# A change to a kernel

A Trainium2 kernel in Tile for eight cores. Each change is traced through the code before it is run; then its result is given, and at the end why.

## The inputs

From the reference program:

~~~python
kernel_name = 'mk_flamingo_gated_d1_seqx_r8_91030b'
~~~

The reference program's inputs, by name, type and shape, before any split over the cores:

~~~text
x: bfloat16 [16, 256, 128]
ctx_512: bfloat16 [16, 1601, 64]
g_xattn: bfloat16 [1]
g_ffn: bfloat16 [1]
L0_xattn_Wk: bfloat16 [128, 128]
L0_xattn_bk: bfloat16 [128]
L0_xattn_Wq: bfloat16 [128, 128]
L0_xattn_bq: bfloat16 [128]
L0_xattn_Wv: bfloat16 [128, 128]
L0_xattn_bv: bfloat16 [128]
L0_xattn_Wck: bfloat16 [64, 128]
L0_xattn_bck: bfloat16 [128]
L0_xattn_Wcq: bfloat16 [128, 128]
L0_xattn_bcq: bfloat16 [128]
L0_xattn_Wcv: bfloat16 [64, 128]
L0_xattn_bcv: bfloat16 [128]
L0_xattn_Wp: bfloat16 [128, 128]
L0_xattn_bp: bfloat16 [128]
L0_ffn_rw1: bfloat16 [128, 512]
L0_ffn_rb1: bfloat16 [512]
L0_ffn_rw2: bfloat16 [512, 8]
L0_ffn_rb2: bfloat16 [8]
L0_ffn_w1: bfloat16 [8, 128, 512]
L0_ffn_b1: bfloat16 [8, 512]
L0_ffn_w2: bfloat16 [8, 512, 128]
L0_ffn_b2: bfloat16 [8, 128]
~~~

## The kernel

This version passes the check below.

~~~python
import contextlib
from collections import deque
import concourse.bass as bass
import concourse.tile as tile
from concourse import mybir
BF = mybir.dt.bfloat16
F32 = mybir.dt.float32
I32 = mybir.dt.int32
ALU = mybir.AluOpType
ACT = mybir.ActivationFunctionType
AX = mybir.AxisListType
PSUM = bass.MemoryType.PSUM
MESH = ("core_a", "core_b", "hbm")
H, D, C, T = 16, 8, 128, 256
NB = 2
UB = 12
LAG = 2
SC = 1.0 / (8.0 ** 0.5)
def input_shard_spec():
    return {"x": (MESH, None, None), "ctx_512": (MESH, None, None)}
def kernel(tc, ins, outs):
    nc = tc.nc
    out = outs[0]
    V, S, G, PE, SP = nc.vector, nc.scalar, nc.gpsimd, nc.tensor, nc.sync
    with contextlib.ExitStack() as st:
        cp = st.enter_context(tc.tile_pool(name="const", bufs=1))
        wk = st.enter_context(tc.tile_pool(name="work", bufs=2))
        pp = st.enter_context(tc.tile_pool(name="probs", bufs=8))
        hp = st.enter_context(tc.tile_pool(name="hp", bufs=6))
        pa = st.enter_context(tc.tile_pool(name="pa", bufs=1, space=PSUM))
        banks = {nm: pa.tile([128, 512], F32, name=nm) for nm in ("acc", "bg")}
        slots = {"acc": (3, 144), "bg": (1, 512)}
        ps_stack = contextlib.ExitStack()
        ps = ps_stack.enter_context(tc.tile_pool(name="ps", bufs=2, space=PSUM))
        def sc_tile(name):
            return ps.tile([128, UB, 128], F32, name=name, tag="sc")
        def carve(bank, shape, dt, slot=0):
            w = slots[bank][1]
            lo = slot * w
            cols = 1
            for d in shape[1:]:
                cols *= d
            ap = banks[bank][0:shape[0], lo:lo + w]
            if dt != F32:
                ap = ap.bitcast(dt)
            ap = ap[:, 0:cols]
            if len(shape) == 3:
                ap = ap.rearrange("p (a b) -> p a b", b=shape[2])
            elif len(shape) == 4:
                ap = ap.rearrange("p (a b c) -> p a b c", b=shape[2], c=shape[3])
            return ap
        def bg_tile(shape, dt, name):
            return carve("bg", shape, dt)
        def acc_tile(shape, dt, slot):
            return carve("acc", shape, dt, slot)
        x_sb = cp.tile([128, 4, C], BF, name="x_sb")
        x_v = ins["x"][:].rearrange("b s c -> (b s) c").rearrange("(t p) c -> p t c", p=128)
        ctx = [cp.tile([128, 13, 64], BF, name=f"ctx{b}") for b in range(NB)]
        Wckv = cp.tile([128, 2, 256], BF, name="Wckv")
        def load_ctx(b, eng):
            eng.dma_start(out=ctx[b][:, 0:12, :], in_=ins["ctx_512"][b, 0:1536, :].rearrange("(p k) c -> p k c", k=12))
        def load_ctx_tail(b, eng):
            eng.dma_start(out=ctx[b][0:65, 12, :], in_=ins["ctx_512"][b, 1536:1601, :])
        def load_w(nm, eng, rows=128, cols=128):
            t = cp.tile([rows, cols], BF, name="w_" + nm)
            eng.dma_start(out=t[:], in_=ins[nm][:, :])
            return t
        def load_col(nm, eng):
            t = cp.tile([128, 1], BF, name="c_" + nm)
            eng.dma_start(out=t[:], in_=ins[nm][:].unsqueeze(1))
            return t
        SP.dma_start(out=x_sb[:, 0, :], in_=x_v[:, 0, :])
        load_ctx(0, SP)
        warm = cp.tile([128, 1], F32, name="warm")
        V.memset(warm[:], 0.0)
        S.activation(out=warm[:], in_=warm[:], func=ACT.Exp)
        for hf in range(2):
            S.dma_start(out=Wckv[64 * hf:64 * hf + 64, hf, 0:128], in_=ins["L0_xattn_Wck"][:, :])
            V.memset(Wckv[64 - 64 * hf:128 - 64 * hf, hf, :], 0.0)
        Wcq = load_w("L0_xattn_Wcq", SP)
        bck = load_col("L0_xattn_bck", SP)
        bcq = load_col("L0_xattn_bcq", SP)
        load_ctx_tail(0, SP)
        for hf in range(2):
            SP.dma_start(out=Wckv[64 * hf:64 * hf + 64, hf, 128:256], in_=ins["L0_xattn_Wcv"][:, :])
        SP.dma_start(out=x_sb[:, 1:4, :], in_=x_v[:, 1:4, :])
        Wq = load_w("L0_xattn_Wq", SP)
        bq = load_col("L0_xattn_bq", SP)
        Wk = load_w("L0_xattn_Wk", SP)
        bk = load_col("L0_xattn_bk", SP)
        Wv = load_w("L0_xattn_Wv", SP)
        load_ctx(1, SP)
        load_ctx_tail(1, SP)
        Wp = load_w("L0_xattn_Wp", SP)
        bv = load_col("L0_xattn_bv", SP)
        bcv = load_col("L0_xattn_bcv", SP)
        g2 = cp.tile([128, 2], BF, name="g2")
        SP.dma_start(out=g2[:, 0:1], in_=ins["g_xattn"][:].unsqueeze(0).broadcast_to([128, 1]))
        SP.dma_start(out=g2[:, 1:2], in_=ins["g_ffn"][:].unsqueeze(0).broadcast_to([128, 1]))
        bp = cp.tile([1, 128], BF, name="bp")
        SP.dma_start(out=bp[:], in_=ins["L0_xattn_bp"][:].unsqueeze(0))
        rb2 = cp.tile([1, 8], BF, name="rb2")
        SP.dma_start(out=rb2[:], in_=ins["L0_ffn_rb2"][:].unsqueeze(0))
        b2 = cp.tile([8, 128], BF, name="b2")
        SP.dma_start(out=b2[:], in_=ins["L0_ffn_b2"][:, :])
        w1raw = cp.tile([128, 9, 512], BF, name="w1raw")
        w127 = cp.tile([128, 9, 512], BF, name="w127")
        SP.dma_start(out=w1raw[:, 8, :], in_=ins["L0_ffn_rw1"][:, :])
        SP.dma_start(out=w127[:, 8, :], in_=ins["L0_ffn_rw1"][127:128, :].broadcast_to([128, 512]))
        SP.dma_start(out=w1raw[:, 0:8, :], in_=ins["L0_ffn_w1"][:].rearrange("e c h -> c e h"))
        SP.dma_start(out=w127[:, 0:8, :], in_=ins["L0_ffn_w1"][:].rearrange("e c h -> c e h")[127:128].broadcast_to([128, 8, 512]))
        w2 = cp.tile([128, 8, 4, C], BF, name="w2")
        for e in range(8):
            SP.dma_start(out=w2[:, e], in_=ins["L0_ffn_w2"][e].rearrange("(k p) c -> p k c", p=128))
        rw2 = cp.tile([128, 4, 8], BF, name="rw2")
        SP.dma_start(out=rw2[:], in_=ins["L0_ffn_rw2"][:].rearrange("(k p) e -> p k e", p=128))
        hmask = cp.tile([128, H], F32, name="hmask")
        G.memset(hmask[:], 1.0)
        G.affine_select(out=hmask[:], in_=hmask[:], pattern=[[-8, H]], compare_op=ALU.is_ge, fill=0.0, base=0, channel_multiplier=1)
        G.affine_select(out=hmask[:], in_=hmask[:], pattern=[[8, H]], compare_op=ALU.is_ge, fill=0.0, base=7, channel_multiplier=-1)
        hm = cp.tile([128, H, 128], BF, name="hm")
        for h0 in range(0, H, 8):
            S.copy(out=hm[:, h0:h0 + 8, :], in_=hmask[:, h0:h0 + 8].unsqueeze(2).broadcast_to([128, 8, 128]))
        ident = cp.tile([128, 128], BF, name="ident")
        V.memset(ident[:], 1.0)
        G.affine_select(out=ident[:], in_=ident[:], pattern=[[-1, 128]], compare_op=ALU.is_equal, fill=0.0, base=0, channel_multiplier=1)
        zer = cp.tile([128, 512], BF, name="zer")
        V.memset(zer[:], 0.0)
        ones1 = cp.tile([1, 128], BF, name="ones1")
        G.memset(ones1[:], 1.0)
        twos1 = cp.tile([1, 128], BF, name="twos1")
        G.memset(twos1[:], 2.0)
        v9c = [cp.tile([128, 12, H, 9], BF, name=f"v9c{b}") for b in range(NB)]
        v9s = cp.tile([128, 4, H, 9], BF, name="v9s")
        v9t = [cp.tile([128, 8, 2, 9], BF, name=f"v9t{b}") for b in range(NB)]
        v9l = [cp.tile([16, H, 9], BF, name=f"v9l{b}") for b in range(NB)]
        G.memset(v9c[0][:, :, :, 8:9], 1.0)
        for b in range(NB):
            G.memset(v9t[b][:], 0.0)
            for u in range(2):
                G.memset(v9t[b][64 * u:64 * u + 64, :, u, 8:9], 1.0)
        G.memset(v9s[:, :, :, 8:9], 1.0)
        G.memset(v9c[1][:, :, :, 8:9], 1.0)
        def layer_norm(src, dst, n, tagp):
            mv = wk.tile([128, n, 2], F32, name=tagp + "mv", tag="mv")
            for t in range(n):
                sts = wk.tile([128, 6], F32, name=tagp + "st", tag="st")
                V.bn_stats(out=sts[:], in_=src(t))
                V.bn_aggr(out=mv[:, t, :], in_=sts[:])
            var = wk.tile([128, n], F32, name=tagp + "var", tag="var")
            V.tensor_scalar(out=var[:], in0=mv[:, :, 1], scalar1=1e-5, scalar2=None, op0=ALU.add)
            y = wk.tile([128, n], F32, name=tagp + "y", tag="y")
            V.tensor_scalar(out=y[:].bitcast(I32), in0=var[:].bitcast(I32), scalar1=1, scalar2=None, op0=ALU.logical_shift_right)
            V.tensor_scalar(out=y[:].bitcast(I32), in0=y[:].bitcast(I32), scalar1=-1, scalar2=0x5F3759DF, op0=ALU.mult, op1=ALU.add)
            tmp = wk.tile([128, n], F32, name=tagp + "tmp", tag="tmp")
            for _ in range(2):
                V.tensor_mul(out=tmp[:], in0=y[:], in1=y[:])
                V.scalar_tensor_tensor(out=tmp[:], in0=tmp[:], scalar=-0.5, in1=var[:], op0=ALU.mult, op1=ALU.mult)
                V.scalar_tensor_tensor(out=y[:], in0=tmp[:], scalar=1.5, in1=y[:], op0=ALU.add, op1=ALU.mult)
            for t in range(n):
                V.tensor_scalar(out=dst(t), in0=src(t), scalar1=mv[:, t, 0:1], scalar2=y[:, t:t + 1], op0=ALU.subtract, op1=ALU.mult)
        xn = cp.tile([128, 4, C], BF, name="xn")
        xT = cp.tile([128, 512], BF, name="xT")
        bias_f = {}
        def fcol(nm, col):
            t = cp.tile([128, 1], F32, name="f_" + nm)
            V.tensor_copy(out=t[:], in_=col[:])
            bias_f[nm] = t
        kT = cp.tile([128, 512], BF, name="kT")
        qT = cp.tile([128, 512], BF, name="qT")
        cqT = cp.tile([128, 512], BF, name="cqT")
        cqbd = [cp.tile([128, H, 128], BF, name=f"cqbd{t}") for t in range(4)]
        qbd = [cp.tile([128, H, 128], BF, name=f"qbd{t}") for t in range(4)]
        def transpose_x(t0, n):
            p = bg_tile([128, n * 128], BF, "ptx")
            for t in range(t0, t0 + n):
                PE.transpose(out=p[:, (t - t0) * 128:(t - t0 + 1) * 128], in_=xn[:, t, :], identity=ident[:])
            V.tensor_copy(out=xT[:, t0 * 128:(t0 + n) * 128], in_=p)
        def proj(W, bias, dst, lo, n):
            p = bg_tile([128, 512], F32, "pproj")
            PE.matmul(p[:, 0:n], W[:], xT[:, lo:lo + n], start=True, stop=True)
            V.tensor_scalar(out=dst[:, lo:lo + n], in0=p[:, 0:n], scalar1=bias_f[bias][:], scalar2=None, op0=ALU.add)
        def blockdiag(dst, src, t, h0, n):
            V.tensor_tensor(out=dst[t][:, h0:h0 + n, :], in0=src[:, t * 128:(t + 1) * 128].unsqueeze(1).broadcast_to([128, n, 128]), in1=hm[:, h0:h0 + n, :], op=ALU.mult)
        def vproj():
            p = bg_tile([128, 4, 128], F32, "pv")
            for t in range(4):
                PE.matmul(p[:, t, :], xT[:, t * 128:(t + 1) * 128], Wv[:], start=True, stop=True)
            V.tensor_copy(out=v9s[:, :, :, 0:8], in_=p.rearrange("p t (h d) -> p t h d", d=8))
        cT = [cp.tile([128, 7, 128], BF, name=f"cT{b}") for b in range(NB)]
        ckT = [cp.tile([128, 1601], BF, name=f"ckT{b}") for b in range(NB)]
        klbd = [cp.tile([128, H], BF, name=f"klbd{b}") for b in range(NB)]
        Pm = [cp.tile([16, 256], BF, name=f"Pm{b}") for b in range(NB)]
        def copy(eng, out, in_):
            if eng is S:
                S.copy(out=out, in_=in_)
            else:
                eng.tensor_copy(out=out, in_=in_)
        def ctx_tr(b, pt, eng):
            for m in range(6):
                PE.transpose(out=pt[:, m, :], in_=ctx[b][:, 2 * m:2 * m + 2, :].rearrange("p k c -> p (k c)"), identity=ident[:])
            if b:
                PE.transpose(out=pt[0:64, 6, 0:65], in_=ctx[b][0:65, 12, :], identity=ident[0:65, 0:65])
            copy(eng, cT[b][:, 0:6, :], pt[:, 0:6, :])
            if b:
                copy(eng, cT[b][0:64, 6, 0:65], pt[0:64, 6, 0:65])
        def ctx_k(b, lo, hi, p, eng):
            a = lo
            while a < hi:
                hf, m = divmod(a, 6)
                w = min(4, hi - a, 6 - m)
                PE.matmul(p[:, (a - lo) * 128:(a - lo + w) * 128], Wckv[:, hf, 0:128], cT[b][:, m:m + w, :], start=True, stop=True)
                a += w
            o = ckT[b][:, lo * 128:hi * 128]
            if eng is S:
                S.activation(out=o, in_=p[:, 0:(hi - lo) * 128], func=ACT.Identity, bias=bias_f["bck"][:])
            else:
                V.tensor_scalar(out=o, in0=p[:, 0:(hi - lo) * 128], scalar1=bias_f["bck"][:], scalar2=None, op0=ALU.add)
        def ctx_v(b, j0):
            p = bg_tile([128, 4, 128], F32, "pcv")
            for j in range(j0, j0 + 4):
                hf, m = divmod(j, 6)
                PE.matmul(p[:, j - j0, :], cT[b][:, m, :], Wckv[:, hf, 128:256], start=True, stop=True)
            V.tensor_copy(out=v9c[b][:, j0:j0 + 4, :, 0:8], in_=p.rearrange("p j (h d) -> p j h d", d=8))
        def ctx_tr_tail(b):
            pt = bg_tile([128, 128], BF, "ptt")
            PE.transpose(out=pt[0:64, 0:65], in_=ctx[b][0:65, 12, :], identity=ident[0:65, 0:65])
            V.tensor_copy(out=cT[b][0:64, 6, 0:65], in_=pt[0:64, 0:65])
        def ctx_tail(b):
            cl = wk.tile([64, 16], BF, name="cl", tag="cl")
            V.tensor_copy(out=cl[:], in_=cT[b][0:64, 6, 64:65].broadcast_to([64, 16]))
            p = bg_tile([128, 512], F32, "ptail")
            PE.matmul(p[:, 0:65], Wckv[0:64, 0, 0:128], cT[b][0:64, 6, 0:65], start=True, stop=True)
            for hf in range(2):
                PE.matmul(p[64 * hf:64 * hf + 64, 128:256], cT[b][0:64, 6, 0:64], Wckv[0:64, 0, 128:256], start=True, stop=True)
            PE.matmul(p[0:16, 256:384], cl[:], Wckv[0:64, 0, 128:256], start=True, stop=True)
            V.tensor_scalar(out=ckT[b][:, 1536:1601], in0=p[:, 0:65], scalar1=bias_f["bck"][:], scalar2=None, op0=ALU.add)
            for u in range(2):
                V.tensor_copy(out=v9t[b][64 * u:64 * u + 64, :, u, 0:8], in_=p[64 * u:64 * u + 64, 128 + 64 * u:192 + 64 * u].rearrange("p (h d) -> p h d", d=8))
            V.tensor_tensor(out=v9l[b][:, :, 0:8], in0=p[0:16, 256:384].rearrange("p (h d) -> p h d", d=8), in1=ident[0:16, 0:16].unsqueeze(2).broadcast_to([16, H, 8]), op=ALU.mult)
            V.tensor_copy(out=v9l[b][:, :, 8], in_=ident[0:16, 0:16])
            klf = wk.tile([128, 1], F32, name="klf", tag="klf")
            V.tensor_copy(out=klf[:], in_=ckT[b][:, 1600:1601])
            V.tensor_scalar(out=klbd[b][:], in0=hmask[:], scalar1=klf[:], scalar2=None, op0=ALU.mult)
        def mini(b):
            p = bg_tile([16, 256], F32, "pmini")
            PE.matmul(p[:], klbd[b][:], cqT[:, b * T:(b + 1) * T], start=True, stop=True)
            S.activation(out=Pm[b][:], in_=p[:], func=ACT.Exp, scale=SC)
        tg = cp.tile([128, 2], F32, name="tg")
        def gates():
            S.activation(out=tg[:], in_=g2[:], func=ACT.Tanh)
            V.tensor_scalar(out=htf[:], in0=tg[:, 1:2], scalar1=0.5, scalar2=None, op0=ALU.mult)
        w1p = cp.tile([128, 9, 512], BF, name="w1p")
        def prep_w1():
            for e in (8, 0, 1, 2, 3, 4, 5, 6, 7):
                G.tensor_sub(out=w1p[:, e, :], in0=w1raw[:, e, :], in1=w127[:, e, :])
            SP.dma_start(out=w1p[127:128, 8, :], in_=ins["L0_ffn_rb1"][:].unsqueeze(0))
            SP.dma_start(out=w1p[127:128, 0:8, :], in_=ins["L0_ffn_b1"][:, :].unsqueeze(0))
        crow = cp.tile([1, 128], BF, name="crow")
        def prep_crow():
            bs = cp.tile([128, 1], BF, name="bs")
            V.tensor_add(out=bs[:], in0=bv[:], in1=bcv[:])
            p = bg_tile([1, 128], F32, "pcr")
            PE.matmul(p[:], bs[:], Wp[:], start=True, stop=True)
            V.tensor_add(out=crow[:], in0=p[:], in1=bp[:])
        x2 = cp.tile([128, 4, C], F32, name="x2")
        xn2 = cp.tile([128, 4, C], BF, name="xn2")
        x2T = [cp.tile([128, 128], BF, name=f"x2T{t}") for t in range(4)]
        ysc = {}
        def normalise(t, kind, acc):
            rec = wk.tile([128, H], F32, name="rec", tag="rec")
            V.reciprocal(out=rec[:], in_=acc[:, :, 8])
            y = wk.tile([128, H, 8], F32, name="y" + kind, tag="y" + kind)
            V.tensor_mul(out=y[:], in0=acc[:, :, 0:8], in1=rec[:].unsqueeze(2).broadcast_to([128, H, 8]))
            ysc[t, kind] = y
            if t < 3:
                V.memset(acc, 0.0)
        def chain(t):
            st_ = {}
            def a():
                y = wk.tile([128, C], BF, name="yb", tag="yb")
                V.tensor_add(out=y[:], in0=ysc[t, "c"][:].rearrange("p h d -> p (h d)"), in1=ysc[t, "s"][:].rearrange("p h d -> p (h d)"))
                st_["y"] = y
            def b():
                pt = bg_tile([128, 128], BF, "pty")
                PE.transpose(out=pt, in_=st_["y"][:], identity=ident[:])
                yT = wk.tile([128, 128], BF, name="yT", tag="yT")
                V.tensor_copy(out=yT[:], in_=pt)
                st_["yT"] = yT
            def c():
                po = bg_tile([128, 128], F32, "po")
                PE.matmul(po, st_["yT"][:], Wp[:], start=True, stop=False)
                PE.matmul(po, ones1[:], crow[:], start=False, stop=True)
                V.scalar_tensor_tensor(out=x2[:, t, :], in0=po, scalar=tg[:, 0:1], in1=x_sb[:, t, :], op0=ALU.mult, op1=ALU.add)
                layer_norm(lambda _: x2[:, t, :], lambda _: xn2[:, t, :], 1, f"ln2{t}")
                V.memset(xn2[:, t, 127:128], 1.0)
            def d():
                p2 = bg_tile([128, 128], BF, "pt2")
                PE.transpose(out=p2, in_=xn2[:, t, :], identity=ident[:])
                V.tensor_copy(out=x2T[t][:], in_=p2)
            return [lambda: [a(), b()], c, d]
        out_sb = cp.tile([128, 4, C], BF, name="out_sb")
        oacc = cp.tile([128, 4, C], F32, name="oacc")
        we = cp.tile([128, 4, 8], F32, name="we")
        htf = cp.tile([128, 1], F32, name="htf")
        def router(t, h, half):
            r = {}
            def a():
                pl = bg_tile([128, 8], F32, "pl")
                for k in range(4):
                    PE.matmul(pl, h()[:, k, :], rw2[:, k, :], start=(k == 0), stop=False)
                PE.matmul(pl, ones1[:] if half == 1.0 else twos1[:], rb2[:], start=False, stop=True)
                lg = wk.tile([128, 8], F32, name="lg", tag="lg")
                V.tensor_copy(out=lg[:], in_=pl)
                mx = wk.tile([128, 8], F32, name="mx", tag="mx")
                V.max(out=mx[:], in_=lg[:])
                dd = wk.tile([128, 1], F32, name="dd", tag="dd")
                V.tensor_sub(out=dd[:], in0=mx[:, 0:1], in1=mx[:, 1:2])
                r.update(lg=lg, mx=mx, dd=dd)
            def b():
                th = wk.tile([128, 1], F32, name="th", tag="th")
                S.activation(out=th[:], in_=r["dd"][:], func=ACT.Tanh, scale=0.5 * half)
                thf = wk.tile([128, 1], F32, name="thf", tag="thf")
                V.tensor_scalar(out=thf[:], in0=th[:], scalar1=tg[:, 1:2], scalar2=None, op0=ALU.mult)
                p2f = wk.tile([128, 1], F32, name="p2f", tag="p2f")
                V.tensor_scalar(out=p2f[:], in0=thf[:], scalar1=-0.5, scalar2=htf[:], op0=ALU.mult, op1=ALU.add)
                wa = wk.tile([128, 8], F32, name="wa", tag="wa")
                wb = wk.tile([128, 8], F32, name="wb", tag="wb")
                V.tensor_scalar(out=wa[:], in0=r["lg"][:], scalar1=r["mx"][:, 1:2], scalar2=p2f[:], op0=ALU.is_ge, op1=ALU.mult)
                V.tensor_scalar(out=wb[:], in0=r["lg"][:], scalar1=r["mx"][:, 0:1], scalar2=thf[:], op0=ALU.is_ge, op1=ALU.mult)
                web = wk.tile([128, 8], BF, name="web", tag="web")
                V.tensor_add(out=web[:], in0=wa[:], in1=wb[:])
                if half == 1.0:
                    V.tensor_add(out=we[:, t, :], in0=wa[:], in1=wb[:])
                else:
                    V.tensor_add(out=wa[:], in0=wa[:], in1=wb[:])
                    V.tensor_scalar(out=we[:, t, :], in0=wa[:], scalar1=half, scalar2=None, op0=ALU.mult)
                r["web"] = web
            def c():
                pw = bg_tile([8, 128], BF, "pw")
                PE.transpose(out=pw, in_=r["web"][:], identity=ident[:])
                weT = wk.tile([8, 128], BF, name="weT", tag="weT")
                V.tensor_copy(out=weT[:], in_=pw)
                r["weT"] = weT
            def d():
                pq = bg_tile([128, 128], F32, "pq")
                PE.matmul(pq, r["weT"][:], b2[:], start=True, stop=True)
                V.tensor_add(out=oacc[:, t, :], in0=pq, in1=x2[:, t, :])
            return [a, b, c, d]
        def ffn_early(t):
            hs = {}
            ph = {}
            po_ap = acc_tile([128, 128], F32, 2)
            def hidden(e):
                p = bg_tile([128, 4, 128], F32, "phe")
                for k in range(4):
                    PE.matmul(p[:, k, :], w1p[:, e, k * 128:(k + 1) * 128], x2T[t][:], start=True, stop=True)
                ph[e] = p
            def act(e):
                hs[e] = hp.tile([128, 4, 128], BF, name="hse", tag="hse")
                th = hp.tile([128, 4, 128], BF, name="tht", tag="tht")
                S.activation(out=th[:], in_=ph[e], func=ACT.Tanh, scale=0.5)
                V.scalar_tensor_tensor(out=hs[e][:], in0=th[:], scalar=1.0, in1=ph[e], op0=ALU.add, op1=ALU.mult)
            def outm(e):
                for k in range(4):
                    PE.matmul(po_ap, hs[e][:, k, :], w2[:, e, k, :], start=False, stop=False, skip_group_check=True)
            def stt(e):
                dst = oacc if e < 7 else out_sb
                V.scalar_tensor_tensor(out=dst[:, t, :], in0=po_ap, scalar=we[:, t, e:e + 1], in1=oacc[:, t, :], op0=ALU.mult, op1=ALU.add)
                V.memset(po_ap, 0.0)
            ra, rb, rc, rd = router(t, lambda: hs[8], 0.5)
            def start():
                while f"chain{t}" not in done:
                    side.popleft()()
            groups = [[start], [lambda: hidden(8), lambda: act(8)],
                      [ra], [rb], [rc], [rd],
                      [lambda: hidden(0), lambda: act(0)]]
            for e in range(1, 8):
                groups.append([lambda e=e: [outm(e - 1), hidden(e)], lambda e=e: [act(e), stt(e - 1)]])
            groups.append([lambda: outm(7)])
            groups.append([lambda: stt(7)])
            if t == 1:
                groups.append([lambda: gather(0, 2)])
            return groups
        out_v = out[:].rearrange("b s c -> (b s) c").rearrange("(r t p) c -> p r t c", r=8, p=128)
        def gather(t0, n):
            every = cp.tile([128, 8, n * C], BF, name=f"every{t0}")
            with tc.collective(replica_groups=[list(range(8))], shared_outs=[every[:]], sems=1) as cc:
                (recv,) = cc.sems
                cc.remote_dma_broadcast_einops(every[:], out_sb[:, t0:t0 + n, :].rearrange("p t c -> p (t c)"), remote_sem=recv, repeat="R p f -> S p R f")
                cc.wait_inc(recv, 16, acquire=[every[:]])
            for t in range(n):
                SP.dma_start(out=out_v[:, :, t0 + t, :], in_=every[:, :, t * C:(t + 1) * C])
        bgq = deque()
        cur = deque()
        side = deque()
        done = set()
        clock = {"side": 0}
        def add(fn, *args, label=None, w=1):
            bgq.append([(fn, args, label, w)])
        def add_group(fns):
            bgq.append([(f, (), None, 1) for f in fns])
        def step():
            if not cur:
                if not bgq:
                    return 1
                cur.extend(bgq.popleft())
            fn, args, label, w = cur.popleft()
            fn(*args)
            if label:
                done.add(label)
            return w
        def pump():
            for _ in range(2):
                if step():
                    break
            clock["side"] += 1
            if side and not cur and clock["side"] >= 2:
                side.popleft()()
                clock["side"] = 0
        def flush():
            while cur or bgq or side:
                while cur:
                    step()
                if side:
                    side.popleft()()
                step()
        def need(label):
            while label not in done:
                step()
        def keep_warm(n, src):
            for _ in range(n):
                PE.matmul(banks["acc"][:], zer[:, 0:128], src, start=True, stop=True, skip_group_check=True)
        ms = contextlib.ExitStack()
        ms.enter_context(tc.manual_schedule(engines={mybir.EngineType.PE, mybir.EngineType.Activation, mybir.EngineType.DVE}))
        keep_warm(8, zer[:])
        layer_norm(lambda _: x_sb[:, 0, :], lambda _: xn[:, 0, :], 1, "ln1a")
        ctx_tr(0, ps.tile([128, 6, 128], BF, name="pt0", tag="sc"), S)
        keep_warm(2, ctx[0][:, 0:8, :])
        fcol("bck", bck)
        transpose_x(0, 1)
        keep_warm(2, ctx[0][:, 0:8, :])
        ctx_k(0, 0, 6, ps.tile([128, 768], F32, name="pk0", tag="sc"), S)
        fcol("bcq", bcq)
        proj(Wcq, "bcq", cqT, 0, 128)
        keep_warm(2, cT[0][:, 0:4, :])
        for h0 in range(0, 16, 4):
            blockdiag(cqbd, cqT, 0, h0, 4)
        def bgk():
            return bg_tile([128, 512], F32, "pkh")
        add(ctx_v, 0, 0)
        add(lambda: ctx_k(0, 6, 10, bgk(), V))
        add(ctx_v, 0, 4)
        add(lambda: ctx_k(0, 10, 12, bgk(), V))
        add(ctx_v, 0, 8, label="ctx0")
        add(lambda: layer_norm(lambda t: x_sb[:, 1 + t, :], lambda t: xn[:, 1 + t, :], 3, "ln1b"), w=0)
        add(ctx_tr_tail, 0)
        add(transpose_x, 1, 3)
        add(ctx_tail, 0)
        add(proj, Wcq, "bcq", cqT, 128, 384, label="tail0")
        add(lambda: [fcol("bq", bq), fcol("bk", bk)], w=0)
        add(proj, Wk, "bk", kT, 0, 512)
        add(proj, Wq, "bq", qT, 0, 512)
        add(vproj)
        add(mini, 0, label="mini0")
        for h0 in range(0, 16, 8):
            add(blockdiag, qbd, qT, 0, h0, 8, label="self0" if h0 else None, w=0)
        for h0 in range(0, 16, 8):
            add(blockdiag, qbd, qT, 1, h0, 8, label="self1" if h0 else None, w=0)
        for h0 in range(0, 16, 8):
            add(blockdiag, cqbd, cqT, 1, h0, 8, label="cross1" if h0 else None, w=0)
        add(gates, w=0)
        add(prep_crow, label="crow")
        add(lambda: ctx_tr(1, bg_tile([128, 7, 128], BF, "ptb"), V))
        add(lambda: ctx_k(1, 0, 4, bgk(), V))
        add(ctx_v, 1, 0)
        add(lambda: ctx_k(1, 4, 8, bgk(), V))
        add(ctx_v, 1, 4)
        add(lambda: ctx_k(1, 8, 12, bgk(), V))
        add(ctx_v, 1, 8)
        add(ctx_tail, 1, label="tail1")
        add(mini, 1, label="mini1")
        for t in (2, 3):
            for nm, dst, src in (("self", qbd, qT), ("cross", cqbd, cqT)):
                for h0 in range(0, 16, 8):
                    add(blockdiag, dst, src, t, h0, 8, label=f"{nm}{t}" if h0 else None, w=0)
        add(prep_w1, w=0)
        done.add("cross0")
        blocks = []
        for t in range(4):
            sl = ([(t, "s0", 0, h) for h in range(H)] if t % 2 else []) + [(t, "sd", 0, h) for h in range(H)]
            cl = [(t, "c", j, h) for j in range(12) for h in range(H)] + [(t, "x", 0, h) for h in range(8)]
            blocks += cl + sl if t == 0 else sl + cl
        left = {}
        for t, kind, j, h in blocks:
            k = (t, "s" if kind[0] == "s" else "c")
            left[k] = left.get(k, 0) + 1
        accs = {}
        def get_acc(t, k):
            if (t, k) not in accs:
                acc = acc_tile([128, H, 9], F32, 0 if k == "c" else (1 if t else 2))
                accs[t, k] = acc
            return accs[t, k]
        def scores(unit):
            s = sc_tile("s")
            i = 0
            while i < len(unit):
                t, kind, j, h = unit[i]
                b = t // 2
                n = 1
                while i + n < len(unit) and (i + n) % 4 and unit[i + n] == (t, kind, j, h + n):
                    n += 1
                if kind == "c":
                    need(f"cross{t}")
                    PE.matmul(s[:, i:i + n, :], ckT[b][:, j * 128:j * 128 + 128], cqbd[t][:, h:h + n, :], start=True, stop=True)
                elif kind == "x":
                    need(f"tail{b}")
                    for u in range(2):
                        PE.matmul(s[64 * u:64 * u + 64, i:i + n, :], ckT[b][:, 1536:1600], cqbd[t][:, 8 * u + h:8 * u + h + n, :], start=True, stop=True)
                else:
                    need(f"self{t}")
                    k0 = b * T if kind == "s0" else t * 128
                    PE.matmul(s[:, i:i + n, :], kT[:, k0:k0 + 128], qbd[t][:, h:h + n, :], start=True, stop=True)
                i += n
            return s
        def mask(unit, P):
            i = 0
            while i < len(unit):
                n = 1
                if unit[i][1] == "sd":
                    while i + n < len(unit) and unit[i + n][1] == "sd":
                        n += 1
                    G.affine_select(out=P[:, i:i + n, :], in_=P[:, i:i + n, :], pattern=[[0, n], [1, 128]], compare_op=ALU.is_ge, fill=0.0, base=0, channel_multiplier=-1)
                i += n
        def pvs(unit, P):
            for i, (t, kind, j, h) in enumerate(unit):
                b = t // 2
                k = "s" if kind[0] == "s" else "c"
                acc = get_acc(t, k)
                if kind == "c":
                    PE.matmul(acc[:, h, :], P[:, i, :], v9c[b][:, j, h, :], start=False, stop=False, skip_group_check=True)
                elif kind == "x":
                    if h == 0:
                        need(f"mini{b}")
                        PE.matmul(acc.rearrange("p h d -> p (h d)"), Pm[b][:, (t % 2) * 128:(t % 2) * 128 + 128], v9l[b][:].rearrange("p h d -> p (h d)"), start=False, stop=False, skip_group_check=True)
                    PE.matmul(acc.rearrange("p (u h) d -> p u h d", u=2)[:, :, h, :], P[:, i, :], v9t[b][:, h], start=False, stop=False, skip_group_check=True)
                else:
                    kt = 2 * b if kind == "s0" else t
                    PE.matmul(acc[:, h, :], P[:, i, :], v9s[:, kt, h, :], start=False, stop=False, skip_group_check=True)
                left[t, k] -= 1
                if left[t, k] == 0:
                    normalise(t, k, acc)
                    if left[t, "c"] == 0 and left[t, "s"] == 0:
                        need("crow")
                        if t < 3:
                            side.extend(chain(t))
                            side.append(lambda t=t: done.add(f"chain{t}"))
                        if t < 2:
                            for g in ffn_early(t):
                                add_group(g)
        units = [blocks[i:i + UB] for i in range(0, len(blocks), UB)]
        pend = deque()
        for ui, unit in enumerate(units):
            s = scores(unit)
            n = len(unit)
            P = pp.tile([128, UB, 128], BF, name="P", tag="P")
            S.activation(out=P[:, 0:n, :], in_=s[:, 0:n, :], func=ACT.Exp, scale=SC)
            mask(unit, P)
            pend.append((unit, P))
            if ui == 2:
                need("ctx0")
            pump()
            if len(pend) > (5 if ui < 8 else LAG):
                pvs(*pend.popleft())
                if len(pend) > LAG:
                    pvs(*pend.popleft())
        while pend:
            pvs(*pend.popleft())
        flush()
        ms.close()
        ps_stack.close()
        fh = st.enter_context(tc.tile_pool(name="fh", bufs=2, space=PSUM))
        fo = st.enter_context(tc.tile_pool(name="fo", bufs=2, space=PSUM))
        for f in chain(3):
            f()
        seq = [(2, 8)] + [(2, e) for e in range(8)] + [(3, 8)] + [(3, e) for e in range(8)]
        hid = {}
        outq = deque()
        pbank = {}
        def expert_out(t, e):
            if e % 4 == 0:
                pbank[t] = fo.tile([128, 4, C], F32, name="poe", tag="poe")
            po = pbank[t][:, e % 4, :]
            for k in range(4):
                PE.matmul(po, hid[t, e][:, k, :], w2[:, e, k, :], start=(k == 0), stop=(k == 3))
            if e % 2:
                for ee in (e - 1, e):
                    dst = oacc if ee < 7 else out_sb
                    V.scalar_tensor_tensor(out=dst[:, t, :], in0=pbank[t][:, ee % 4, :], scalar=we[:, t, ee:ee + 1], in1=oacc[:, t, :], op0=ALU.mult, op1=ALU.add)
            if e == 7:
                gather(t, 1)
        def retire(items):
            for t, e in items:
                if e < 8:
                    expert_out(t, e)
                else:
                    for f in router(t, lambda: hid[t, 8], 1.0):
                        f()
        for i in range(0, len(seq), 2):
            items = seq[i:i + 2]
            p = fh.tile([128, 8, 128], F32, name="ph", tag="ph")
            for a, (t, e) in enumerate(items):
                for k in range(4):
                    PE.matmul(p[:, 4 * a + k, :], w1p[:, e, k * 128:(k + 1) * 128], x2T[t][:], start=True, stop=True)
            h = hp.tile([128, 8, 128], BF, name="hT", tag="hT")
            S.activation(out=h[:], in_=p[:], func=ACT.Silu)
            for a, (t, e) in enumerate(items):
                hid[t, e] = h[:, 4 * a:4 * a + 4, :]
            outq.append(items)
            if len(outq) > 2:
                retire(outq.popleft())
        while outq:
            retire(outq.popleft())
~~~

## The check

Each version is built for the chip and then run in the instruction-level simulator with its race detector on. The run must end, and the outputs must be finite and agree with the reference within bounds. A version can fail by a data race, a semaphore race, a deadlock, NaN or inf, wrong values, a read of memory that it has not written, or a refusal by the build. The simulator fills memory that was never written with NaN and refuses most reads of bytes that still belong to an earlier tile. Tile gives a tile its slot at its first write; tiles of one tag take their slots in the order in which the code first writes them, while other ready work may be reordered; a deadlock over slots is found when the kernel is built.

## Change 1, to the kernel above

~~~diff
--- before.py
+++ after.py
@@ -298,7 +298,7 @@
                 p2 = bg_tile([128, 128], BF, "pt2")
                 PE.transpose(out=p2, in_=xn2[:, t, :], identity=ident[:])
                 V.tensor_copy(out=x2T[t][:], in_=p2)
-            return [lambda: [a(), b()], c, d]
+            return [a, b, c, d]
         out_sb = cp.tile([128, 4, C], BF, name="out_sb")
         oacc = cp.tile([128, 4, C], F32, name="oacc")
         we = cp.tile([128, 4, 8], F32, name="we")
@@ -330,11 +330,7 @@
                 V.tensor_scalar(out=wb[:], in0=r["lg"][:], scalar1=r["mx"][:, 0:1], scalar2=thf[:], op0=ALU.is_ge, op1=ALU.mult)
                 web = wk.tile([128, 8], BF, name="web", tag="web")
                 V.tensor_add(out=web[:], in0=wa[:], in1=wb[:])
-                if half == 1.0:
-                    V.tensor_add(out=we[:, t, :], in0=wa[:], in1=wb[:])
-                else:
-                    V.tensor_add(out=wa[:], in0=wa[:], in1=wb[:])
-                    V.tensor_scalar(out=we[:, t, :], in0=wa[:], scalar1=half, scalar2=None, op0=ALU.mult)
+                V.tensor_add(out=we[:, t, :], in0=wa[:], in1=wb[:])
                 r["web"] = web
             def c():
                 pw = bg_tile([8, 128], BF, "pw")
@@ -347,41 +343,22 @@
                 PE.matmul(pq, r["weT"][:], b2[:], start=True, stop=True)
                 V.tensor_add(out=oacc[:, t, :], in0=pq, in1=x2[:, t, :])
             return [a, b, c, d]
-        def ffn_early(t):
-            hs = {}
-            ph = {}
-            po_ap = acc_tile([128, 128], F32, 2)
-            def hidden(e):
+        def router_early(t):
+            r = {}
+            def hidden():
                 p = bg_tile([128, 4, 128], F32, "phe")
                 for k in range(4):
-                    PE.matmul(p[:, k, :], w1p[:, e, k * 128:(k + 1) * 128], x2T[t][:], start=True, stop=True)
-                ph[e] = p
-            def act(e):
-                hs[e] = hp.tile([128, 4, 128], BF, name="hse", tag="hse")
-                th = hp.tile([128, 4, 128], BF, name="tht", tag="tht")
-                S.activation(out=th[:], in_=ph[e], func=ACT.Tanh, scale=0.5)
-                V.scalar_tensor_tensor(out=hs[e][:], in0=th[:], scalar=1.0, in1=ph[e], op0=ALU.add, op1=ALU.mult)
-            def outm(e):
-                for k in range(4):
-                    PE.matmul(po_ap, hs[e][:, k, :], w2[:, e, k, :], start=False, stop=False, skip_group_check=True)
-            def stt(e):
-                dst = oacc if e < 7 else out_sb
-                V.scalar_tensor_tensor(out=dst[:, t, :], in0=po_ap, scalar=we[:, t, e:e + 1], in1=oacc[:, t, :], op0=ALU.mult, op1=ALU.add)
-                V.memset(po_ap, 0.0)
-            ra, rb, rc, rd = router(t, lambda: hs[8], 0.5)
-            def start():
-                while f"chain{t}" not in done:
-                    side.popleft()()
-            groups = [[start], [lambda: hidden(8), lambda: act(8)],
-                      [ra], [rb], [rc], [rd],
-                      [lambda: hidden(0), lambda: act(0)]]
-            for e in range(1, 8):
-                groups.append([lambda e=e: [outm(e - 1), hidden(e)], lambda e=e: [act(e), stt(e - 1)]])
-            groups.append([lambda: outm(7)])
-            groups.append([lambda: stt(7)])
-            if t == 1:
-                groups.append([lambda: gather(0, 2)])
-            return groups
+                    PE.matmul(p[:, k, :], w1p[:, 8, k * 128:(k + 1) * 128], x2T[t][:], start=True, stop=True)
+                r["p"] = p
+                mid["v"] = True
+            def act():
+                r["h"] = hp.tile([128, 4, 128], BF, name="hse", tag="hse", bufs=2)
+                th = hp.tile([128, 4, 128], BF, name="tht", tag="tht", bufs=2)
+                S.activation(out=th[:], in_=r["p"], func=ACT.Tanh, scale=0.5)
+                V.scalar_tensor_tensor(out=r["h"][:], in0=th[:], scalar=1.0, in1=r["p"], op0=ALU.add, op1=ALU.mult)
+                mid["v"] = False
+            ra, rb, rc, rd = router(t, lambda: r["h"], 0.5)
+            return [[(hidden, 1), (act, "pre"), (ra, 1), (rb, "pre"), (rc, 1), (rd, 1)]]
         out_v = out[:].rearrange("b s c -> (b s) c").rearrange("(r t p) c -> p r t c", r=8, p=128)
         def gather(t0, n):
             every = cp.tile([128, 8, n * C], BF, name=f"every{t0}")
@@ -396,33 +373,40 @@
         side = deque()
         done = set()
         clock = {"side": 0}
+        mid = {"v": False}
         def add(fn, *args, label=None, w=1):
             bgq.append([(fn, args, label, w)])
         def add_group(fns):
-            bgq.append([(f, (), None, 1) for f in fns])
+            bgq.append([(f, (), None, w) for f, w in fns])
+        def peek():
+            if not cur and bgq:
+                cur.extend(bgq.popleft())
+            return cur[0][3] if cur else None
         def step():
-            if not cur:
-                if not bgq:
-                    return 1
-                cur.extend(bgq.popleft())
+            if peek() is None:
+                return 1
             fn, args, label, w = cur.popleft()
             fn(*args)
             if label:
                 done.add(label)
             return w
+        def pump_pre():
+            if peek() == "pre":
+                step()
+                return True
+            return False
         def pump():
-            for _ in range(2):
-                if step():
-                    break
             clock["side"] += 1
-            if side and not cur and clock["side"] >= 2:
+            if side and clock["side"] >= 2 and not mid["v"]:
                 side.popleft()()
                 clock["side"] = 0
+                return
+            for _ in range(2):
+                if peek() == "pre" or step():
+                    break
         def flush():
             while cur or bgq or side:
-                while cur:
-                    step()
-                if side:
+                if side and not mid["v"]:
                     side.popleft()()
                 step()
         def need(label):
@@ -554,70 +538,69 @@
                         need("crow")
                         if t < 3:
                             side.extend(chain(t))
-                            side.append(lambda t=t: done.add(f"chain{t}"))
-                        if t < 2:
-                            for g in ffn_early(t):
-                                add_group(g)
+                            side.append(lambda t=t: [add_group(g) for g in router_early(t)])
         units = [blocks[i:i + UB] for i in range(0, len(blocks), UB)]
         pend = deque()
         for ui, unit in enumerate(units):
             s = scores(unit)
             n = len(unit)
             P = pp.tile([128, UB, 128], BF, name="P", tag="P")
+            pre = pump_pre()
             S.activation(out=P[:, 0:n, :], in_=s[:, 0:n, :], func=ACT.Exp, scale=SC)
             mask(unit, P)
             pend.append((unit, P))
             if ui == 2:
                 need("ctx0")
-            pump()
             if len(pend) > (5 if ui < 8 else LAG):
                 pvs(*pend.popleft())
                 if len(pend) > LAG:
                     pvs(*pend.popleft())
+            if not pre:
+                pump()
         while pend:
             pvs(*pend.popleft())
         flush()
-        ms.close()
         ps_stack.close()
         fh = st.enter_context(tc.tile_pool(name="fh", bufs=2, space=PSUM))
         fo = st.enter_context(tc.tile_pool(name="fo", bufs=2, space=PSUM))
-        for f in chain(3):
-            f()
-        seq = [(2, 8)] + [(2, e) for e in range(8)] + [(3, 8)] + [(3, e) for e in range(8)]
         hid = {}
-        outq = deque()
         pbank = {}
+        seq = [(t, e) for t in range(3) for e in range(8)] + [(3, 8)] + [(3, e) for e in range(8)]
+        steps = chain(3)
+        r3 = router(3, lambda: hid[3, 8], 1.0)
+        at = {0: [steps[0]], 1: [steps[1]], 2: [steps[2]], 6: [steps[3]], 15: [r3[0]], 16: [r3[1]], 17: [r3[2], r3[3]]}
         def expert_out(t, e):
             if e % 4 == 0:
                 pbank[t] = fo.tile([128, 4, C], F32, name="poe", tag="poe")
             po = pbank[t][:, e % 4, :]
             for k in range(4):
                 PE.matmul(po, hid[t, e][:, k, :], w2[:, e, k, :], start=(k == 0), stop=(k == 3))
-            if e % 2:
-                for ee in (e - 1, e):
+            if e % 4 == 3:
+                for ee in range(e - 3, e + 1):
                     dst = oacc if ee < 7 else out_sb
                     V.scalar_tensor_tensor(out=dst[:, t, :], in0=pbank[t][:, ee % 4, :], scalar=we[:, t, ee:ee + 1], in1=oacc[:, t, :], op0=ALU.mult, op1=ALU.add)
-            if e == 7:
-                gather(t, 1)
-        def retire(items):
-            for t, e in items:
-                if e < 8:
-                    expert_out(t, e)
-                else:
-                    for f in router(t, lambda: hid[t, 8], 1.0):
-                        f()
-        for i in range(0, len(seq), 2):
-            items = seq[i:i + 2]
-            p = fh.tile([128, 8, 128], F32, name="ph", tag="ph")
-            for a, (t, e) in enumerate(items):
-                for k in range(4):
-                    PE.matmul(p[:, 4 * a + k, :], w1p[:, e, k * 128:(k + 1) * 128], x2T[t][:], start=True, stop=True)
-            h = hp.tile([128, 8, 128], BF, name="hT", tag="hT")
-            S.activation(out=h[:], in_=p[:], func=ACT.Silu)
-            for a, (t, e) in enumerate(items):
-                hid[t, e] = h[:, 4 * a:4 * a + 4, :]
-            outq.append(items)
-            if len(outq) > 2:
-                retire(outq.popleft())
-        while outq:
-            retire(outq.popleft())
+        outq = deque()
+        pairs = [seq[i:i + 2] for i in range(0, len(seq), 2)]
+        n = len(pairs)
+        for i in range(n + 2):
+            if i < n:
+                items = pairs[i]
+                p = fh.tile([128, 8, 128], F32, name="ph", tag="ph")
+                for a, (t, e) in enumerate(items):
+                    for k in range(4):
+                        PE.matmul(p[:, 4 * a + k, :], w1p[:, e, k * 128:(k + 1) * 128], x2T[t][:], start=True, stop=True)
+                h = hp.tile([128, 8, 128], BF, name="hT", tag="hT")
+                m = 4 * len(items)
+                S.activation(out=h[:, 0:m, :], in_=p[:, 0:m, :], func=ACT.Silu)
+                for a, (t, e) in enumerate(items):
+                    hid[t, e] = h[:, 4 * a:4 * a + 4, :]
+                outq.append(items)
+            for f in at.get(i, []):
+                f()
+            if i >= 2:
+                for t, e in outq.popleft():
+                    if e < 8:
+                        expert_out(t, e)
+                        if e == 7 and t:
+                            gather(*{1: (0, 2), 2: (2, 1), 3: (3, 1)}[t])
+        ms.close()
~~~

### Trace

1. The hunks, in diff order.
 - `chain`: returns four separate steps `[a, b, c, d]`. They use bank `bg`, tags `yb`, `yT`, and `x2T[t]`.
 - `router`: `we[:, t, :]` is now always `wa + wb`, with no `half` factor.
 - `ffn_early` becomes `router_early`: hidden layer of index 8 only, in `bg`. Tags `hse`, `tht` get `bufs=2`. Use of `acc` slot 2 as an expert accumulator ends.
 - Queue: new `mid`, `peek`, `pump_pre`, the weight `"pre"`, and a new `flush`. `side` now adds the router group.
 - Main loop: `pump_pre` sits before the Exp, and `pump` moves after `pvs`.
 - Tail: `ms.close()` moves to the end. `seq` covers t = 0..3, the dictionary `at` places chain(3) and router(3), `expert_out` accumulates every four experts, and gathers move here.

2. `chain` split. Each of b, c, d writes `bg` and reads it back within the same function, so other work between steps cannot overwrite a live result. `y` passes from a to b through tag `yb` (2 buffers). Only one chain is ever part-way through in `side`, so that tag is never over-subscribed.

3. Router scaling. With `half = 0.5` the early hidden value is (tanh(p/2)+1)·p = 2·silu(p), so logits are doubled and `twos1` doubles the bias. The comparisons are unaffected, and the Tanh scale 0.25 on a doubled difference gives tanh(d/2). `wa + wb` is therefore the true weight. The old halving compensated for the doubled expert hidden values. All experts now use `func=ACT.Silu` in the tail, so unhalved `we` is the right scale.

4. Can something overwrite `bg` between `hidden` and `act`? `hidden` sets `mid["v"] = True` and `act` clears it. `pump` and `flush` test `not mid["v"]` before taking from `side`. `need` calls `step`, which takes `cur[0]`, and that is `act`, since all six entries were put in `cur` together. `pump` declines on `peek() == "pre"`, and the next `pump_pre` runs it. No foreign `bg` writer fits in the gap.

5. Does the router group see its inputs? It is appended by the last `side` entry, after d wrote `x2T[t]`. `bgq` is in order and `prep_w1` was queued at setup, so `w1p[:, 8]` comes first. `gates`, which writes `htf` and `tg`, is queued before `prep_crow`, and `need("crow")` runs before `side.extend(chain(t))`. So `tg` and `htf` precede their readers.

6. `flush` ends: with `side` empty and `cur`/`bgq` non-empty, `step` drains. With `mid` true, `act` is in `cur`. For t = 2 the last side entry adds a group and the loop condition sees `bgq`. On leaving, `we` and `oacc` for t = 0, 1, 2 are written by rb and rd.

7. PSUM in the tail: `acc` and `bg` take 2 banks, `fh` takes 2 × 4096 B = 4 banks, `fo` takes 2 × 2048 B = 2 banks. The total is 8. SBUF falls by 8 × 1024 B per partition in `hse`/`tht`. The three `every` tiles existed before at the same sizes.

8. The tail by hand. `seq` has 24 entries for t = 0..2, then (3,8), then (3,0)..(3,7): 33 entries, 17 pairs, the last a single. `n = 17`, so i runs 0..18. Pair k is computed at i = k and retired at i = k + 2 (`if i >= 2: ... outq.popleft()`).
 - i = 0: pair 0 = (0,0),(0,1); chain(3) a runs.
 - i = 2: pair 2; chain(3) c; pair 0 retired, and `poe` is allocated at e = 0.
 - i = 3: pair 1 = (0,2),(0,3) retired; e = 3 reads `we[:,0,:]` and `oacc[:,0,:]`, both written (step 6).
 - i = 6: chain(3) d writes `x2T[3]`, before its first use at i = 12.
 - i = 9: pair 7 = (1,6),(1,7) retired, `gather(0, 2)`; `out_sb` rows 0 and 1 are written by their e = 7.

9. Slots of `hT`: six buffers. At i = 15, tiles 12..15 are the newest, and `hid[3, 8]` (tile 12) is read by `r3[0]`. Slot reuse of tile 12 would come at tile 18, which never exists. `poe` has two slots, each read out by e%4 == 3 before the second next allocation. No slot cycle appears under the manual order.

10. Question: is router(3) complete before t = 3's first accumulation? Pair 12 = (3,8),(3,0); 13 = (3,1),(3,2); 14 = (3,3),(3,4); 15 = (3,5),(3,6); 16 = (3,7).
 - i = 14: pair 12 retired; (3,8) is skipped by `if e < 8`; (3,0) goes into `pbank[3]`.
 - i = 15: `r3[0]`; pair 13 retired.
 - i = 16: `r3[1]` writes `we[:, 3, :]`; then pair 14 is retired. `expert_out(3, 3)` meets `if e % 4 == 3` and issues four `V.scalar_tensor_tensor(... in1=oacc[:, t, :] ...)` with t = 3, ee = 0..3.
 - i = 17: `r3[2]`, `r3[3]`; the last holds `V.tensor_add(out=oacc[:, t, :], in0=pq, in1=x2[:, t, :])`.

11. Who writes `oacc[:, 3, :]` before i = 16? The tile comes from `cp` and nothing sets it to zero. Its writers are router d and `expert_out` only. Router d for t = 0..2 writes the other rows, and `ffn_early`, now gone, never touched row 3. So the ee = 0 operation at i = 16 reads 128 fp32 columns that nothing has written. DVE order is program order under the manual schedule, and Tile's dependencies follow program order, so nothing can bring `r3[3]` forward.

12. Consequence: ee = 0 would combine never-written bytes (NaN fill) with the expert output and store the result to `oacc[:, 3, :]`, if the read were let through. At i = 17 `r3[3]` overwrites that row with `pq + x2`, so experts 0..3 of t = 3 would also be lost from the final sum. Experts 4..7 are added at i = 18. The output for that tile would be finite but wrong, yet the unwritten read comes earlier.

13. Remaining places: `gather(2, 1)` at i = 13 and `gather(3, 1)` at i = 18 follow their `out_sb` writes. `S.activation` on `h[:, 0:m, :]` with m = 4 at i = 16 limits the read to the written half of `ph`, so that partial tile closes.

14. Weighing: the read of `oacc[:, 3, :]` at i = 16 is certain on every schedule and precedes any value comparison. The lost experts (wrong values) come second, and any NaN on the way would be the same fault's effect. The forecast is a failure by a read of memory never written.

Verdict before the run: it reads memory that it has not written, or goes out of bounds (chance of passing: 4 in 100).

### Result

The version read memory that it had not written, or went out of bounds.

~~~text
concourse.bass_interp.WorkerFailure: Worker process crashed during simulation: 1 (exit code 1), 2 (exit code 1), 3 (exit code 1), 4 (exit code 1), 5 (exit code 1), 6 (exit code 1), 7 (exit code 1), 8 (exit code 1)
Worker 1 raised RuntimeError: Attempt to read data for sbuf tensor oacc_244 (id: 74) accessed memory that's uninitialized
(The other workers' errors are in this exception's `raised`, and on stderr.)
~~~

## Trying a fix

Steps 10 and 11 found this: worker 1's uninitialized `oacc_244` is the row `oacc[:, 3, :]`, read by `expert_out(3, 3)` at i = 16 while `r3[3]` stands at i = 17. The router must finish by i = 16, before that iteration's retirement.

~~~diff
--- before.py
+++ after.py
@@ -569,5 +569,5 @@
         steps = chain(3)
         r3 = router(3, lambda: hid[3, 8], 1.0)
-        at = {0: [steps[0]], 1: [steps[1]], 2: [steps[2]], 6: [steps[3]], 15: [r3[0]], 16: [r3[1]], 17: [r3[2], r3[3]]}
+        at = {0: [steps[0]], 1: [steps[1]], 2: [steps[2]], 6: [steps[3]], 14: [r3[0]], 15: [r3[1]], 16: [r3[2], r3[3]]}
         def expert_out(t, e):
             if e % 4 == 0:
~~~

`hid[3, 8]` exists from i = 12, so `r3[0]` can run at i = 14. At i = 16 the `at` steps precede retirement, so `r3[3]` initializes row 3 before ee = 0 adds to it, and nothing overwrites the sums later. No tile or byte is added, and each router step still reads back its own `bg` result. The remaining risk is a race or wrong value in the new queue or gathers that the crash hid; the trace shows none. Chance of passing: 90 in 100.

The patched version passed the check.

The run confirms that with `r3[2]` and `r3[3]` at i = 16 row 3 is initialized before experts 0..3 are added, and that the sums agree with the reference; the patched version was not run on a chip. The patch cures the fault, keeps the change and gives up only the later placement of router(3). Moving `r3[0]` and `r3[1]` one iteration earlier was not tested alone.

## Why change 1 failed

The rule is that an accumulator row is written in program order before its first read; it comes from the code. No memset covers `oacc`, so router step d must come first. Before the change, `retire` ran the whole router of (3, 8) before it reached (3, 0), in queue order, so no placement by hand was needed.

A chip would be harmed too (not run). By the code, `r3[3]` at i = 17 would overwrite the sums of experts 0..3, so tile 3 would come out wrong whatever bytes stood there.

The trace in hindsight. The forecast was right, and by the real cause; steps 10 and 11 decided it. Recounted, there are 33 entries, 17 pairs, i from 0 to 18, 8 PSUM banks, and 8 × 1024 B less in `hse` and `tht`; all agree. One detail of step 6 is loose: in `flush` a `step()` follows the `side` entry in the same iteration and, where `cur` is empty and `bgq` holds nothing else, moves the new group from `bgq` into `cur` and runs its first entry, so the loop condition then sees `cur`; the group is drained either way. The second consequence in step 12, experts 0..3 overwritten, is absent from the patched version, where `r3[3]` precedes the accumulation. Its pass also supports steps 2 to 9 and 13, in the simulator only; it shares their code except that `r3[0]`, which step 9 places at i = 15, runs at i = 14. Step 11 reasoned about Tile's ordering from the manual schedule and needed no left-out line.

To carry over. When a software-pipelined loop gets hand-placed steps and a coarser accumulation interval, compute the iteration at which each tile's first accumulation retires. Check that the step initialising its accumulator row is placed no later, counting whether placed steps run before or after retirement.
